# Expert bias added on the Vector engine from a broadcast copy, with a four-deep one-hot routing pipeline placed in buffers left free after attention

A Trainium2 kernel in raw Bass, reviewed for correctness before it was run.

## The reference

~~~python
import numpy as np
import jax
import jax.numpy as jnp
def _softmax(x, axis=-1):
    return jax.nn.softmax(x, axis=axis)
def _gelu(x):
    return jax.nn.gelu(x, approximate=True)
def _silu(x):
    return jax.nn.silu(x)
def _sigmoid(x):
    return jax.nn.sigmoid(x)
def _layernorm(x, axis=-1, eps=1e-05):
    m = jnp.mean(x, axis=axis, keepdims=True)
    v = jnp.var(x, axis=axis, keepdims=True)
    return (x - m) / jnp.sqrt(v + eps)
def _scatter_add(tgt, idx, src, axis=0):
    return tgt.at[idx].add(src)
def _segment_sum(src, seg, n):
    return jax.ops.segment_sum(src, seg, n)
kernel_name = 'mk_adj_ffn_d1_adj_r2_ca9358'
def setup_inputs(seed: int=0):
    np.random.seed(seed)
    _w = jnp.asarray
    def _rec_inputs():
        import jax
        import jax.numpy as jnp
        _gk = jax.random.key(seed)
        x = -0.0002928 + 1 * jax.random.normal(jax.random.fold_in(_gk, 1), (64, 128, 128), jnp.float32)
        _w = (1.0 + jnp.arange(128, dtype=jnp.float32)) ** (-0.5)
        _w = _w / _w.mean()
        _pij = jnp.clip(0.015625 * _w[:, None] * _w[None, :], 0.0, 1.0)
        _a = jax.random.uniform(jax.random.fold_in(_gk, 2), (64, 128, 128)) < _pij
        _af = _a.astype(jnp.float32)
        adj = _af
        return (x, adj)
    x, adj = _rec_inputs()
    def _L0_gnn_setup():
        import jax, jax.numpy as jnp
        import numpy as np
        ALPHA = 0.2
        NEG = -9000000000000000.0
        key = jax.random.key(seed)
        k1, k2, k3, k4 = jax.random.split(key, 4)
        B, N, F_in, F_out = (8, 1024, 128, 128)
        x = jax.random.normal(k1, (B, N, F_in), dtype=jnp.float32)
        adj = (jax.random.uniform(k2, (B, N, N)) < 0.05).astype(jnp.float32)
        W = jax.random.normal(k3, (F_in, F_out), jnp.float32) * (1.414 * np.sqrt(2.0 / (F_in + F_out)))
        a = jax.random.normal(k4, (2 * F_out, 1), jnp.float32) * (1.414 * np.sqrt(2.0 / (2 * F_out + 1)))
        return {'input': x, 'adj': adj, 'W': W, 'a': a}
    _L0_gnn_all = _L0_gnn_setup()
    _L0_gnn_in = {k: v for k, v in _L0_gnn_all.items() if k in ('W', 'a')}
    del _L0_gnn_all
    def _L0_ffn_setup():
        import jax, jax.numpy as jnp
        import numpy as np
        TOP_K = 2
        key = jax.random.key(seed)
        ks = jax.random.split(key, 4)
        B, L, D, H, E = (8, 2048, 128, 512, 8)
        s = 0.02
        return {'x': jax.random.normal(ks[0], (B, L, D), jnp.float32), 'Wg': jax.random.normal(ks[1], (D, E), jnp.float32) * s, 'bg': jnp.zeros((E,), jnp.float32), 'W1': jax.random.normal(ks[2], (E, D, H), jnp.float32) * s, 'b1': jnp.zeros((E, H), jnp.float32), 'W2': jax.random.normal(ks[3], (E, H, D), jnp.float32) * s, 'b2': jnp.zeros((E, D), jnp.float32)}
    _L0_ffn_all = _L0_ffn_setup()
    _L0_ffn_in = {k: v for k, v in _L0_ffn_all.items() if k in ('Wg', 'bg', 'W1', 'b1', 'W2', 'b2')}
    del _L0_ffn_all
    return {'x': x, 'adj': adj, 'L0_gnn_W': _L0_gnn_in['W'], 'L0_gnn_a': _L0_gnn_in['a'], 'L0_ffn_Wg': _L0_ffn_in['Wg'], 'L0_ffn_bg': _L0_ffn_in['bg'], 'L0_ffn_W1': _L0_ffn_in['W1'], 'L0_ffn_b1': _L0_ffn_in['b1'], 'L0_ffn_W2': _L0_ffn_in['W2'], 'L0_ffn_b2': _L0_ffn_in['b2']}
def reference(x, adj, L0_gnn_W, L0_gnn_a, L0_ffn_Wg, L0_ffn_bg, L0_ffn_W1, L0_ffn_b1, L0_ffn_W2, L0_ffn_b2):
    import jax
    import jax.numpy as jnp
    def _L0_gnn_ref(input, adj, W, a):
        import jax, jax.numpy as jnp
        import numpy as np
        ALPHA = 0.2
        NEG = -9000000000000000.0
        F_out = W.shape[1]
        h = input @ W
        a1 = a[:F_out, 0]
        a2 = a[F_out:, 0]
        s = jnp.einsum('bnf,f->bn', h, a1 + a2)
        e = jax.nn.leaky_relu(s, ALPHA)[:, :, None]
        logits = jnp.where(adj > 0, e, NEG)
        att = jax.nn.softmax(logits, axis=2)
        h_prime = jnp.einsum('bij,bjf->bif', att, h)
        return jax.nn.elu(h_prime)
    def _L0_ffn_ref(x, Wg, bg, W1, b1, W2, b2):
        import jax, jax.numpy as jnp
        import numpy as np
        TOP_K = 2
        B, L, D = x.shape
        E = W1.shape[0]
        xf = x.reshape(-1, D)
        gate_logits = xf @ Wg + bg
        top_w, top_i = jax.lax.top_k(gate_logits, TOP_K)
        top_w = jax.nn.softmax(top_w, axis=-1)
        w_dense = jnp.sum(jax.nn.one_hot(top_i, E, dtype=xf.dtype) * top_w[..., None], axis=1)
        out = jnp.zeros_like(xf)
        for e in range(E):
            h = jax.nn.gelu(xf @ W1[e] + b1[e], approximate=False)
            out = out + w_dense[:, e:e + 1] * (h @ W2[e] + b2[e])
        return out.reshape(B, L, D)
    x = x + _L0_gnn_ref(_layernorm(x, axis=-1), adj, L0_gnn_W, L0_gnn_a)
    x = x + _L0_ffn_ref(_layernorm(x, axis=-1), L0_ffn_Wg, L0_ffn_bg, L0_ffn_W1, L0_ffn_b1, L0_ffn_W2, L0_ffn_b2)
    return x
_drawn_inputs = setup_inputs
def setup_inputs(seed=0):
    import zlib
    import numpy as np
    out = dict(_drawn_inputs(seed))
    spreads = {'L0_ffn_bg': (0.0, 0.1), 'L0_ffn_b1': (0.0, 0.595), 'L0_ffn_b2': (0.0, 0.1)}
    factors = {}
    for name, (base, spread) in spreads.items():
        noise = np.random.default_rng([zlib.crc32(name.encode()), seed]).standard_normal(out[name].shape)
        drawn = base * np.exp(spread * noise) if base else spread * noise
        out[name] = jnp.asarray(drawn.astype(out[name].dtype))
    for name, factor in factors.items():
        out[name] = (out[name] * factor).astype(out[name].dtype)
    return out
~~~

## The kernel before

This version passed the check below.

Parts that the change does not touch are left out, as marked.

~~~python
from contextlib import ExitStack
import concourse.bass as bass
from concourse import mybir
ALU = mybir.AluOpType
ACT = mybir.ActivationFunctionType
AX = mybir.AxisListType
F32 = mybir.dt.float32
F32R = mybir.dt.float32r
BF16 = mybir.dt.bfloat16
I32 = mybir.dt.int32
P = 128
ALPHA = 0.2
NEG = -9000000000000000.0
EPS = 1e-5
LOW = -3.0e38
def gat_moe(nc, x, adj, W, a, Wg, bg, W1, b1, W2, b2, out):
    B, N, D = x.shape
    E, _, H = W1.shape
    T = B * N
    G = 4
    NB = B // G
    C = H // P
    K = 2
    SLOTS = -(-(T * K // P + E - 1) // 4) * 4
# ... lines 25 to 28 left out
    with ExitStack() as ctx:
        def sb(name, shape, dt=F32):
            return ctx.enter_context(nc.sbuf_tensor(name, shape, dt))
        def sem(name):
            return ctx.enter_context(nc.semaphore(name))
        tok_dram = nc.dram_tensor("tok_dram", (T, D), F32, kind="Internal").ap()
        y_dram = nc.dram_tensor("y_dram", (K * T + SLOTS * P, D), F32, kind="Internal").ap()
        b_dram = nc.dram_tensor("b_dram", (2, E * (H + D)), F32R, kind="Internal").ap()
        tok_store = tok_dram.rearrange("(b g n) d -> b n g d", g=G, n=N)
        y_load = y_dram[0:K * T, :].rearrange("(k b g n) d -> k b n g d", k=K, g=G, n=N)
        bank = [ctx.enter_context(nc.psum_tensor(f"bank{i}", [P, 512], F32)) for i in range(8)]
        ident = sb("ident", [P, P])
        ones = sb("ones", [P, P])
        lower = sb("lower", [P, P])
        ones_r = sb("ones_r", [2, P], F32R)
        w_gat_s = sb("w_gat_s", [P, D + 1])
        w_gat = w_gat_s[:, 0:D]
# ... lines 46 to 49 left out
        b_gate = sb("b_gate", [P, E])
        HALF = H // 2
        w_raw = sb("w_raw", [P, 2, 2, HALF])
        w1_hi = sb("w1_hi", [P, E, H], F32R)
        w1_lo = sb("w1_lo", [P, E, H], F32R)
        w2_hl = sb("w2_hl", [P, E, C, 2, D], F32R)
        BR = E * (H + D) // P
        b_raw = sb("b_raw", [BR, P])
        b_high = sb("b_high", [BR, P], F32R)
        b_low = sb("b_low", [BR, P], F32R)
        b_hl = sb("b_hl", [2, E * (H + D)], F32R)
        b1_hl = b_hl[:, 0:E * H].rearrange("p (e h) -> p e h", e=E)
        b2_hl = b_hl[:, E * H:E * (H + D)].rearrange("p (e d) -> p e d", e=E)
        x_all = sb("x_all", [P, B, D])
        x_ring = sb("x_ring", [P, 2, G, D])
        x2_ring = sb("x2_ring", [P, 2, G, D])
        adj_ring = sb("adj_ring", [P, 2, G, N])
        mask = sb("mask", [P, 2, G, N])
        stats = sb("stats", [P, G, 6])
# ... lines 69 to 98 left out
        GROUPS = K * B
# ... lines 100 to 104 left out
        QUAD = 4
        iota_q = sb("iota_q", [P, P, QUAD], BF16)
        iota_s = sb("iota_s", [P, SLOTS, QUAD], BF16)
        iota_sf = sb("iota_sf", [1, SLOTS])
        code = sb("code", [P, GROUPS], BF16)
        node = sb("node", [P, 1])
        pad_row = sb("pad_row", [P, SLOTS])
        reset = sb("reset", [P, E, B])
        first = sb("first", [P, 2, B])
        work = [t[:].rearrange("p g n -> p (g n)").rearrange("p (b e) -> p b e", b=B) for t in (xnT, xn2T)]
        key = sb("key", [P, K, B])
        chosen = xn[:].rearrange("p k g d -> p (k g d)").rearrange("p (k b e) -> p k b e", k=K, b=B)
        member, upto = [adj_ring[:, i].rearrange("p g n -> p (g n)").rearrange("p (e b) -> p e b", e=E) for i in range(2)]
        rows = sb("rows", [P, 6, E])
        rows_i = sb("rows_i", [P, 2, E], I32)
        pos = sb("pos", [P, GROUPS])
        pos_i = sb("pos_i", [P, 3, GROUPS], I32)
        pos_q = sb("pos_q", [P, GROUPS], BF16)
        pos_s = sb("pos_s", [P, GROUPS], BF16)
        gap = sb("gap", [P, B])
        gate = sb("gate", [P, K, B])
        past = h_sb[0:1].rearrange("p k g d -> p (k g d)")[:, 0:(E - 1) * SLOTS].rearrange("p (e s) -> p e s", e=E - 1)
        slot_e = sb("slot_e", [1, SLOTS])
        slot_expert = sb("slot_expert", [1, SLOTS], I32)
        hot_q = sb("hot_q", [P, 2, P, QUAD], BF16)
        hot_s = sb("hot_s", [P, 2, SLOTS, QUAD], BF16)
        hot_sv = sb("hot_sv", [P, 2, 2, SLOTS, QUAD], BF16)
        places = w_raw[:].rearrange("p r k h -> p (r k h)")[:, 0:6 * SLOTS].rearrange("p (k s) -> p k s", k=6)
        found, row = places[:, 0:2, :], places[:, 2:6, :]
        gather_row = sb("gather_row", [P, SLOTS], I32)
        y_row = sb("y_row", [P, SLOTS], I32)
        gidx = [sb(f"gidx{i}", [P, 1], I32) for i in range(4)]
        yidx = [sb(f"yidx{i}", [P, 1], I32) for i in range(4)]
        xg = [x_less1[:, i, :] for i in range(4)]
        xg_hi = sb("xg_hi", [P, 2, P], F32R)
        xg_lo = sb("xg_lo", [P, 2, P], F32R)
        hT_hi = sb("hT_hi", [P, 2, H], F32R)
        hT_lo = sb("hT_lo", [P, 2, H], F32R)
        y_sb = [exp_u[:, i, :] for i in range(4)]
        y_in = [xn, h_sb]
        x_in = [sem(f"x_in{i}") for i in range(2)]
        ring_in = [sem(f"ring_in{i}") for i in range(2)]
        x2_kept = [sem(f"x2_kept{i}") for i in range(2)]
        adj_in = [sem(f"adj_in{i}") for i in range(2)]
        const_in, b_in = sem("const_in"), sem("b_in")
        w_in = [sem(f"w_in{i}") for i in range(4)]
        made, made_i, made_c = sem("made"), sem("made_i"), sem("made_c")
        a_summed, wT_done, wT_copied, ws_done, ws_copied = (
            sem("a_summed"), sem("wT_done"), sem("wT_copied"), sem("ws_done"), sem("ws_copied"))
        w_high, w_low = sem("w_high"), sem("w_low")
        b_parted = [sem(f"b_parted{i}") for i in range(2)]
        b_high_made, b_low_made, b_joined = sem("b_high_made"), sem("b_low_made"), sem("b_joined")
        stat_step, rstd_step, normed = sem("stat_step"), sem("rstd_step"), sem("normed")
        xT_done, xT_copied = sem("xT_done"), sem("xT_copied")
        h_done, h_copied = sem("h_done"), sem("h_copied")
# ... lines 160 to 172 left out
        hot_coded, hot_used = sem("hot_coded"), sem("hot_used")
        hot_made, hot_scaled = sem("hot_made"), sem("hot_scaled")
        back_made, back2_made = sem("back_made"), sem("back2_made")
        elu_made, less1_made = sem("elu_made"), sem("less1_made")
        found_copied = sem("found_copied")
        experts_known = sem("experts_known")
        gidx_set, yidx_set = sem("gidx_set"), sem("yidx_set")
        gathered = [sem(f"gathered{i}") for i in range(4)]
        scattered = [sem(f"scattered{i}") for i in range(4)]
        gT_done, gT_high, gT_low = sem("gT_done"), sem("gT_high"), sem("gT_low")
        pre_done, gelu_done = sem("pre_done"), sem("gelu_done")
        hT_done, hT_high, hT_low_done = sem("hT_done"), sem("hT_high"), sem("hT_low_done")
        y_done, y_copied = sem("y_done"), sem("y_copied")
        y0_in = [sem(f"y0_in{i}") for i in range(2)]
        y1_in = [sem(f"y1_in{i}") for i in range(2)]
        first_added, both_added = sem("first_added"), sem("both_added")
        out_sent = [sem(f"out_sent{i}") for i in range(2)]
        HEAD, SOFT = 4, 11
        def attention_steps(eng, step):
            def at(i):
                step(i // 2, i % 2, lambda k: 0 <= i - k < NB)
            for i in range(6):
                at(i)
# ... lines 196 to 200 left out
        def batch(q, r, k):
            e = (r - k) % 2
            turn = q + (r - k - e) // 2
            return turn * 2 + e, e, turn
        def slot_steps(eng, step):
            def at(i):
                step(i // 4, i % 4, lambda k: 0 <= i - k < SLOTS)
            for i in range(8):
                at(i)
            with eng.Fori(2, SLOTS // 4) as q:
                for r in range(4):
                    step(q, r, lambda k: True)
            for i in range(SLOTS, SLOTS + 7):
                at(i)
        def slot(q, r, k):
            e = (r - k) % 4
            turn = q + (r - k - e) // 4
            return turn * 4 + e, e, turn
        def hot_steps(eng, step):
            step(0, 0, True, False)
            step(1, 1, False, False)
            with eng.Fori(1, GROUPS // QUAD // 2 - 1) as q:
                for r in range(2):
                    step(q * 2 + r, r, False, False)
            step(GROUPS // QUAD - 2, 0, False, False)
            step(GROUPS // QUAD - 1, 1, False, True)
        def wait(eng, semaphore, value):
            if not isinstance(value, int) or value > 0:
                eng.wait_ge(semaphore, value)
        def expert_of(t, e):
            return t[bass.ds(e, 1)].rearrange("o a b -> (o a) b")
        def one(t, e):
            v = t[:, bass.ds(e, 1)]
            return v.rearrange("p o h -> p (o h)") if len(v.shape) == 3 else v.rearrange("p o c k d -> p (o c) k d")
        def flat(ap):
            return ap.rearrange("p g d -> p (g d)")
        def some(t, j):
            return t[:, bass.ds(j * G, G), :]
# ... lines 239 to 242 left out
        def _(sp):
            def load(q, r, has):
                if has(0):
                    j, e, turn = batch(q, r, 0)
                    wait(sp, normed, j - 1)
                    sp.dma_start(x_ring[:, e], dram(x_dram, j)).then_inc(ring_in[e], 16)
                if has(5):
                    j, e, turn = batch(q, r, 5)
                    sp.wait_ge(normed2, j + 1)
                    sp.dma_start(dram(tok_store, j), xn2[:, e]).then_inc(tok_out[e], 16)
                    sp.dma_start(some(x_all, j), x2_ring[:, e]).then_inc(x2_kept[e], 16)
                if has(0):
                    j, e, turn = batch(q, r, 0)
                    wait(sp, x_in[e], turn * 16)
                    sp.dma_start(some(x_all, j), dram(x_dram, j)).then_inc(x_in[e], 16)
                    wait(sp, mask_made, j - 1)
                    sp.dma_start(adj_ring[:, e], dram(adj_dram, j)).then_inc(adj_in[e], 16)
                if has(0):
                    wait(sp, w_low, j - 1)
                    sp.dma_start(w_raw[:, e, 0, :], expert_of(W1, turn)[:, e * HALF:(e + 1) * HALF]
                                 ).then_inc(w_in[e], 16)
                    sp.dma_start(w_raw[:, e, 1, :].rearrange("p (c d) -> p c d", d=D),
                                 expert_of(W2, turn).rearrange("(c p) d -> p c d", p=P)[:, e * C // 2:(e + 1) * C // 2, :]
                                 ).then_inc(w_in[2 + e], 16)
            sp.dma_start(w_gat, W).then_inc(const_in, 16)
            for t in range(2):
                sp.dma_start(a_both[:, t:t + 1], a[t * D:(t + 1) * D, :]).then_inc(const_in, 16)
            sp.dma_start(w_gate[:], Wg).then_inc(const_in, 16)
            sp.dma_start(b_gate[:], bg.partition_broadcast(P)).then_inc(const_in, 16)
            attention_steps(sp, load)
            for e in range(2):
                sp.wait_ge(tok_out[e], 16 * NB // 2)
            sp.sem_inc(tokens_stored, 1)
            for e in range(4):
                sp.wait_ge(scattered[e], 16 * SLOTS // 4)
            def fetch(q, r):
                j = q * 2 + r
                wait(sp, both_added, j - 1)
                sp.dma_start(y_in[0][:, r, :, 0:D], y_load[0, bass.ds(j, 1)].rearrange("o n g d -> (o n) g d")).then_inc(y0_in[r], 16)
                sp.dma_start(y_in[1][:, r, :, 0:D], y_load[1, bass.ds(j, 1)].rearrange("o n g d -> (o n) g d")).then_inc(y1_in[r], 16)
            for r in range(2):
                fetch(0, r)
# ... lines 285 to 288 left out
        def _(pool):
# ... lines 290 to 317 left out
            last.then_inc(made_c, 1)
            def step(q, r, has):
                if has(0):
                    j, e, turn = batch(q, r, 0)
                    wait(pool, normed, j - 1)
                    pool.wait_ge(stat_step, 2 * j + 2)
                    pool.nop(nofuse=True)
                    pool.tensor_tensor(mv[:, e, :, 1], mv[:, e, :, 1], eps[:], ALU.add).then_inc(rstd_step, 1)
                    pool.wait_ge(rstd_step, 2 * j + 1)
                    pool.tensor_tensor(rstd[:, e, :], mv[:, e, :, 1], half[:], ALU.pow).then_inc(rstd_step, 1)
                if has(2):
# ... lines 329 to 331 left out
                    pool.tensor_tensor(x_less1[:], some(x_all, j), minus1[:, 0:1].unsqueeze(2).to_broadcast([P, G, D]),
                                       ALU.add).then_inc(less1_made, 1)
                if has(3):
                    j, e, turn = batch(q, r, 3)
                    wait(pool, normed2, j - 1)
                    pool.wait_ge(stat2_step, 2 * j + 2)
                    pool.tensor_tensor(mv2[:, e, :, 1], mv2[:, e, :, 1], eps[:], ALU.add).then_inc(rstd2_step, 1)
                    pool.wait_ge(rstd2_step, 2 * j + 1)
                    pool.tensor_tensor(rstd2[:, e, :], mv2[:, e, :, 1], half[:], ALU.pow).then_inc(rstd2_step, 1)
                if has(1):
# ... lines 342 to 344 left out
                    w2_part = slice(e * C // 2, (e + 1) * C // 2)
                    pool.tensor_tensor(one(w1_lo, turn)[:, w1_part], w_raw[:, e, 0, :],
                                       one(w1_hi, turn)[:, w1_part].bitcast(F32), ALU.subtract)
                    pool.tensor_tensor(one(w2_hl, turn)[:, w2_part, 1, :], w_raw[:, e, 1, :].rearrange("p (c d) -> p c d", d=D),
                                       one(w2_hl, turn)[:, w2_part, 0, :].bitcast(F32), ALU.subtract).then_inc(w_low, 1)
            attention_steps(pool, step)
            pool.wait_ge(b_high_made, 1)
            pool.tensor_tensor(b_low[:], b_raw[:], b_high[:].bitcast(F32), ALU.subtract).then_inc(b_low_made, 1)
            pool.wait_ge(b_low_made, 1)
            pool.dma_start(b_dram[0].rearrange("(r p) -> r p", p=P), b_high[:]).then_inc(b_parted[0], 16)
            pool.dma_start(b_dram[1].rearrange("(r p) -> r p", p=P), b_low[:]).then_inc(b_parted[1], 16)
            pool.wait_ge(b_parted[0], 16)
            pool.wait_ge(b_parted[1], 16)
            pool.dma_start(b_hl[:], b_dram).then_inc(b_joined, 16)
            def step(q, r, has):
                if has(0):
                    j, e, turn = slot(q, r, 0)
                    pool.wait_ge(gidx_set, j + 1)
                    wait(pool, gT_done, j - 3)
                    pool.nop(nofuse=True)
                    pool.indirect_dma_start(xg[e], None, tok_dram, bass.IndirectOffsetOnAxis(ap=gidx[e][:], axis=0)
                                            ).then_inc(gathered[e], 16)
                if has(6):
                    j, e, turn = slot(q, r, 6)
                    pool.wait_ge(yidx_set, j + 1)
                    pool.wait_ge(y_copied, j + 1)
                    pool.nop(nofuse=True)
                    pool.indirect_dma_start(y_dram, bass.IndirectOffsetOnAxis(ap=yidx[e][:], axis=0), y_sb[e], None
                                            ).then_inc(scattered[e], 16)
            pool.wait_ge(tokens_stored, 1)
            slot_steps(pool, step)
        @block.scalar
        def _(act):
            b1_rows = b1.rearrange("e (c p) -> (e c) p", p=P)
            act.dma_start(b_raw[0:E * C, :], b1_rows).then_inc(b_in, 16)
            act.dma_start(b_raw[E * C:BR, :], b2).then_inc(b_in, 16)
            act.wait_ge(wT_done, 1)
            act.activation(w_gatT[:], bank[0][:, 0:P], ACT.Copy).then_inc(wT_copied, 1)
            act.wait_ge(ws_done, 1)
            act.activation(w_gat_s[:, D:D + 1], bank[1][:, 0:1], ACT.Copy).then_inc(ws_copied, 1)
            def step(q, r, has):
                if has(2):
                    j, e, turn = batch(q, r, 2)
# ... lines 388 to 395 left out
                if has(1):
# ... lines 397 to 399 left out
                    for g in range(G):
                        last = act.activation(xn[:, e, g, :], x_ring[:, e, g, :], ACT.Identity,
                                              bias=back[:, e, g:g + 1], scale=rstd[:, e, g:g + 1])
                    last.then_inc(normed, 1)
                if has(1):
                    j, e, turn = batch(q, r, 1)
# ... lines 406 to 408 left out
                if has(4):
# ... lines 410 to 413 left out
                    for g in range(G):
                        last = act.activation(xn2[:, e, g, :], x2_ring[:, e, g, :], ACT.Identity,
                                              bias=back2[:, e, g:g + 1], scale=rstd2[:, e, g:g + 1])
                    last.then_inc(normed2, 1)
                if has(2):
                    j, e, turn = batch(q, r, 2)
# ... lines 420 to 431 left out
                if has(0):
                    j, e, turn = batch(q, r, 0)
                    act.wait_ge(w_in[e], turn * 16 + 16)
                    act.activation(one(w1_hi, turn)[:, e * HALF:(e + 1) * HALF], w_raw[:, e, 0, :], ACT.Copy)
                    act.wait_ge(w_in[2 + e], turn * 16 + 16)
                    act.activation(one(w2_hl, turn)[:, e * C // 2:(e + 1) * C // 2, 0, :],
                                   w_raw[:, e, 1, :].rearrange("p (c d) -> p c d", d=D), ACT.Copy).then_inc(w_high, 1)
                if has(4):
                    j, e, turn = batch(q, r, 4)
                    act.wait_ge(x2T_done, j + 1)
                    wait(act, logit_done, j)
                    act.activation(xn2T[:].rearrange("p g n -> p (g n)"), bank[2][:], ACT.Copy).then_inc(x2T_copied, 1)
            attention_steps(act, step)
            act.wait_ge(b_in, 32)
            act.activation(b_high[:], b_raw[:], ACT.Copy).then_inc(b_high_made, 1)
            act.wait_ge(gap_made, 1)
            act.activation(gap[:], gap[:], ACT.Exp).then_inc(gap_exp, 1)
            def hot(n, r, first, last):
                act.wait_ge(hot_made, n + 1)
                wait(act, hot_used, n - 1)
                act.activation(hot_sv[:, r, 1].rearrange("p s g -> p (s g)"), hot_s[:, r].rearrange("p s g -> p (s g)"),
                               ACT.Copy, scale=node[:]).then_inc(hot_scaled, 1)
            hot_steps(act, hot)
            act.wait_ge(hot_used, GROUPS // QUAD)
            act.wait_ge(w_low, NB)
            act.activation(found.rearrange("p a s -> p (a s)"), bank[0][:, 0:2 * SLOTS], ACT.Copy).then_inc(found_copied, 1)
            def step(q, r, has):
                if has(3):
                    j, e, turn = slot(q, r, 3)
                    act.wait_ge(gT_done, j + 1)
                    wait(act, pre_done, j - 1)
                    act.activation(xg_hi[:, e % 2], bank[e % 2][:, 0:P], ACT.Copy).then_inc(gT_high, 1)
                if has(4):
                    j, e, turn = slot(q, r, 4)
                    act.wait_ge(pre_done, j + 1)
                    wait(act, hT_done, j - 1)
                    act.activation(act_h[:, e % 2], bank[2 + e % 2][:], ACT.Gelu).then_inc(gelu_done, 1)
                if has(5):
                    j, e, turn = slot(q, r, 5)
                    act.wait_ge(hT_done, j + 1)
                    wait(act, y_done, j - 1)
                    act.activation(hT_hi[:, e % 2], bank[4 + e % 2][:], ACT.Copy).then_inc(hT_high, 1)
            slot_steps(act, step)
            def send(q, r):
                j = q * 2 + r
                act.wait_ge(both_added, j + 1)
                wait(act, out_sent[r], q * 16)
                act.dma_start(dram(out_dram, j), some(x_all, j)).then_inc(out_sent[r], 16)
            for r in range(2):
                send(0, r)
            with act.Fori(1, NB // 2) as q:
                for r in range(2):
                    send(q, r)
            for r in range(2):
                act.wait_ge(out_sent[r], 16 * NB // 2)
        @block.vector
        def _(dve):
            dve.wait_ge(const_in, 80)
            dve.tensor_tensor(a_sum[:], a_both[:, 0:1], a_both[:, 1:2], ALU.add).then_inc(a_summed, 1)
            def step(q, r, has):
                head, tail = [], []
                if has(2):
# ... lines 494 to 548 left out
                if has(5):
                    j5, e5, turn5 = batch(q, r, 5)
                    dve.wait_ge(logit_done, j5 + 1)
                    dve.tensor_tensor(some(logits, j5), bank[2][:, 0:G * E].rearrange("p (g e) -> p g e", g=G),
                                      b_gate[:].unsqueeze(1).to_broadcast([P, G, E]), ALU.add).then_inc(logit_copied, 1)
                if has(3):
                    j3, e3, turn3 = batch(q, r, 3)
# ... lines 556 to 559 left out
                if has(0):
                    dve.wait_ge(adj_in[e0], turn0 * 16 + 16)
                    wait(dve, att_done, j0 - 1)
                    dve.tensor_scalar(mask[:, e0], adj_ring[:, e0], 0.0, None, ALU.is_gt).then_inc(mask_made, 1)
                if has(3):
                    dve.wait_ge(elu_made, j3 + 1)
                    wait(dve, x2_kept[e3], turn3 * 16)
                    wait(dve, normed2, j3 - 1)
                    dve.scalar_tensor_tensor(flat(x2_ring[:, e3]), bank[5 + e3][:], 0.0, flat(xe[:]), ALU.max, ALU.add
                                             ).then_inc(x2_done, 1)
                if has(0):
                    dve.wait_ge(mask_made, j0 + 1)
                    dve.tensor_reduce(edges[:, e0, 0, :], mask[:, e0], AX.X, ALU.add).then_inc(counted, 1)
                if has(3):
                    dve.wait_ge(x2_done, j3 + 1)
# ... lines 575 to 594 left out
            def link(instruction):
                done[0] += 1
                instruction.then_inc(route, 1)
                dve.wait_ge(route, done[0])
            def over_experts(ap):
                return ap.unsqueeze(2).to_broadcast([P, B, E])
            rev_all = rev[:].unsqueeze(1).to_broadcast([P, B, E])
            dve.wait_ge(made_c, 1)
            dve.wait_ge(logit_copied, NB)
            source = logits[:]
            for k in range(K):
# ... lines 606 to 610 left out
                if k == 0:
                    link(dve.scalar_tensor_tensor(work[1].rearrange("p b e -> p (b e)"), chosen[:, 0].rearrange("p b e -> p (b e)"),
                                                  LOW, logits[:].rearrange("p b e -> p (b e)"), ALU.mult, ALU.add))
                    source = work[1]
            dve.tensor_tensor(gap[:], first[:, 1, :], first[:, 0, :], ALU.subtract).then_inc(gap_made, 1)
            link(dve.tensor_tensor(member, chosen[:, 0].rearrange("p b e -> p e b"), chosen[:, 1].rearrange("p b e -> p e b"), ALU.add))
            dve.tensor_tensor_scan(upto.rearrange("p e b -> p (e b)"), reset[:].rearrange("p e b -> p (e b)"),
                                   member.rearrange("p e b -> p (e b)"), 0.0, ALU.mult, ALU.add).then_inc(totals, 1)
            dve.wait_ge(totals, 1)
            dve.wait_ge(counts, 1)
# ... lines 621 to 633 left out
            link(dve.tensor_scalar(pos_i[:, 2, :], pos_i[:, 0, :], 7, None, ALU.logical_shift_right))
            link(dve.tensor_copy(pos_q[:], pos_i[:, 1, :]))
            dve.tensor_copy(pos_s[:], pos_i[:, 2, :]).then_inc(pos_made, 1)
            dve.wait_ge(pos_made, 1)
            def hot(n, r, first, last):
                def per(t, width):
                    return t[:, bass.ds(n * QUAD, QUAD)].unsqueeze(1).to_broadcast([P, width, QUAD])
                wait(dve, hot_used, n - 1)
                wait(dve, hot_scaled, n - 1)
                dve.tensor_tensor(hot_s[:, r], iota_s[:], per(pos_s, SLOTS), ALU.is_equal).then_inc(hot_made, 1)
                dve.tensor_tensor(hot_q[:, r], iota_q[:], per(pos_q, P), ALU.is_equal)
                dve.wait_ge(hot_made, n + 1)
                dve.tensor_tensor(hot_sv[:, r, 0], hot_s[:, r], per(code, SLOTS), ALU.mult).then_inc(hot_coded, 1)
            hot_steps(dve, hot)
            link(dve.tensor_tensor(past, iota_sf[:].unsqueeze(1).to_broadcast([1, E - 1, SLOTS]),
                                   rows[0:1, 1, 0:E - 1].unsqueeze(2).to_broadcast([1, E - 1, SLOTS]), ALU.is_ge))
            link(dve.tensor_reduce(slot_e[:], past.rearrange("p e s -> p s e"), AX.X, ALU.add))
            dve.tensor_copy(slot_expert[:], slot_e[:]).then_inc(experts_known, 1)
            dve.wait_ge(found_copied, 1)
            codes, nodes = found[:, 0, :], found[:, 1, :]
            link(dve.scalar_tensor_tensor(row[:, 0, :], codes, float(P), nodes, ALU.mult, ALU.add))
            link(dve.tensor_scalar(row[:, 1, :], codes, 0.0, None, ALU.is_equal))
            link(dve.tensor_tensor(row[:, 2, :], row[:, 1, :], pad_row[:], ALU.mult))
            link(dve.scalar_tensor_tensor(y_row[:], row[:, 0, :], float(-B * P), row[:, 2, :], ALU.add, ALU.add))
            link(dve.tensor_scalar(row[:, 3, :], codes, float(2 * B), float(-B * P), ALU.is_ge, ALU.mult))
            link(dve.tensor_tensor(row[:, 3, :], row[:, 3, :], row[:, 0, :], ALU.add))
            link(dve.tensor_scalar(gather_row[:], row[:, 3, :], float(-B * P), 0.0, ALU.add, ALU.max))
            dve.wait_ge(gap_exp, 1)
            link(dve.tensor_scalar(gate[:, 1, :], gap[:], 1.0, None, ALU.add))
            link(dve.reciprocal(gate[:, 0, :], gate[:, 1, :]))
            link(dve.tensor_tensor(gate[:, 1, :], gap[:], gate[:, 0, :], ALU.mult))
            def step(q, r, has):
                if has(0):
                    j, e, turn = slot(q, r, 0)
                    wait(dve, gathered[e], turn * 16)
                    dve.tensor_copy(gidx[e][:], gather_row[:, bass.ds(j, 1)]).then_inc(gidx_set, 1)
                if has(6):
                    j, e, turn = slot(q, r, 6)
                    wait(dve, scattered[e], turn * 16)
                    dve.tensor_copy(yidx[e][:], y_row[:, bass.ds(j, 1)]).then_inc(yidx_set, 1)
                if has(3):
                    j, e, turn = slot(q, r, 3)
                    dve.wait_ge(gT_high, j + 1)
                    dve.tensor_tensor(xg_lo[:, e % 2], bank[e % 2][:, 0:P], xg_hi[:, e % 2].bitcast(F32), ALU.subtract
                                      ).then_inc(gT_low, 1)
                if has(5):
                    j, e, turn = slot(q, r, 5)
                    dve.wait_ge(hT_high, j + 1)
                    dve.tensor_tensor(hT_lo[:, e % 2], bank[4 + e % 2][:], hT_hi[:, e % 2].bitcast(F32), ALU.subtract
                                      ).then_inc(hT_low_done, 1)
                if has(6):
                    j, e, turn = slot(q, r, 6)
                    dve.wait_ge(y_done, j + 1)
                    dve.tensor_reduce(y_sb[e], bank[6 + e % 2][:, 0:2 * D].rearrange("p (a d) -> p d a", a=2),
                                      AX.X, ALU.add).then_inc(y_copied, 1)
            slot_steps(dve, step)
            with dve.Fori(0, NB // 2) as q:
# ... lines 691 to 702 left out
        def _(pe):
            pe.wait_ge(made_c, 1)
            pe.wait_ge(const_in, 80)
            pe.transpose(bank[0][:, 0:P], w_gat, ident[:]).then_inc(wT_done, 1)
            pe.wait_ge(wT_copied, 1)
            pe.wait_ge(a_summed, 1)
            pe.matmul(bank[1][:, 0:1], w_gatT[:], a_sum[:], start=True, stop=True).then_inc(ws_done, 1)
            pe.wait_ge(ws_copied, 1)
            def step(q, r, has):
                if has(5):
                    j, e, turn = batch(q, r, 5)
# ... lines 714 to 717 left out
                if has(1):
                    j, e, turn = batch(q, r, 1)
                    pe.wait_ge(normed, j + 1)
                    wait(pe, xT_copied, j)
                    for g in range(G):
# ... lines 723 to 739 left out
                if has(4):
                    j, e, turn = batch(q, r, 4)
                    pe.wait_ge(normed2, j + 1)
                    wait(pe, logit_copied, j)
                    for g in range(G):
                        last = pe.transpose(bank[2][:, g * N:(g + 1) * N], xn2[:, e, g, :], ident[:])
                    last.then_inc(x2T_done, 1)
                if has(2):
# ... lines 748 to 753 left out
                    last.then_inc(u_done, 1)
            attention_steps(pe, step)
            pe.wait_ge(totals, 1)
            pe.matmul(bank[7][:, 0:E], lower[:], upto[:, :, B - 1], start=True, stop=True)
            pe.matmul(bank[7][:, 8:8 + E], ones[:], upto[:, :, B - 1], start=True, stop=True).then_inc(counts, 1)
            def hot(n, r, first, last):
                pe.wait_ge(hot_coded, n + 1)
                pe.wait_ge(hot_scaled, n + 1)
                for g in range(QUAD):
                    mm = pe.matmul(bank[0][:, 0:2 * SLOTS], hot_q[:, r, :, g], hot_sv[:, r].rearrange("p a s g -> p (a s) g")[:, :, g],
                                   start=first and g == 0, stop=last and g == QUAD - 1)
                mm.then_inc(hot_used, 1)
            hot_steps(pe, hot)
            pe.wait_ge(experts_known, 1)
            pe.wait_ge(w_low, NB)
            pe.wait_ge(b_joined, 16)
            pe.wait_ge(found_copied, 1)
            expert_reg = [pe.alloc_register(f"expert{i}") for i in range(4)]
            def expert_in(e):
                return pe.snap(expert_reg[e], min_val=0, max_val=E - 1)
            def step(q, r, has):
                if r % 2 == 0 and has(4):
                    j, e, turn = slot(q, r, 4)
                    pe.load(expert_reg[e:e + 2], slot_expert[0:1, bass.ds(j, 2)])
                if has(3):
                    j, e, turn = slot(q, r, 3)
                    pe.wait_ge(gathered[e], turn * 16 + 16)
                    wait(pe, gT_low, j - 1)
                    pe.transpose(bank[e % 2][:, 0:P], xg[e], ident[:]).then_inc(gT_done, 1)
                if has(4):
                    j, e, turn = slot(q, r, 4)
                    expert = expert_in(e)
                    wait(pe, gelu_done, j - 1)
                    pre = bank[2 + e % 2][:]
                    pe.matmul(pre, ones_r[:], b1_hl[:, bass.ds(expert, 1), :], start=True, stop=False)
                    pe.wait_ge(gT_low, j + 1)
                    pe.matmul(pre, xg_hi[:, e % 2], w1_hi[:, bass.ds(expert, 1), :], start=False, stop=False)
                    pe.matmul(pre, xg_hi[:, e % 2], w1_lo[:, bass.ds(expert, 1), :], start=False, stop=False)
                    pe.matmul(pre, xg_lo[:, e % 2], w1_hi[:, bass.ds(expert, 1), :], start=False, stop=True).then_inc(pre_done, 1)
                if has(5):
                    j, e, turn = slot(q, r, 5)
                    pe.wait_ge(gelu_done, j + 1)
                    wait(pe, hT_low_done, j - 1)
                    for c in range(C):
                        last = pe.transpose(bank[4 + e % 2][:, c * P:(c + 1) * P], act_h[:, e % 2, c * P:(c + 1) * P], ident[:])
                    last.then_inc(hT_done, 1)
                if has(6):
                    j, e, turn = slot(q, r, 6)
# ... lines 802 to 805 left out
                    for c in range(C):
                        pe.matmul(y[:, 0:2 * D], hT_hi[:, e % 2, c * P:(c + 1) * P],
                                  w2_hl[:, bass.ds(expert, 1), c, :, :], start=(c == 0), stop=False)
                        pe.matmul(y[:, 0:D], hT_lo[:, e % 2, c * P:(c + 1) * P],
                                  w2_hl[:, bass.ds(expert, 1), c, 0, :], start=False, stop=False)
                    pe.matmul(y[:, 0:D], ones_r[:], b2_hl[:, bass.ds(expert, 1), :], start=False, stop=True).then_inc(y_done, 1)
            slot_steps(pe, step)
_INS = ['x', 'adj', 'L0_gnn_W', 'L0_gnn_a', 'L0_ffn_Wg', 'L0_ffn_bg', 'L0_ffn_W1', 'L0_ffn_b1', 'L0_ffn_W2', 'L0_ffn_b2']
def kernel(**inputs):
# ... lines 815 to 820 left out
    for name in _INS:
        a = _np.ascontiguousarray(inputs[name])
        arrays[f"in_{name}_dram"] = a
        args.append(nc.dram_tensor(f"in_{name}_dram", a.shape, _mybir.dt.from_np(a.dtype), kind="ExternalInput").ap())
    shape = inputs['x'].shape
    args.append(nc.dram_tensor("out_0_dram", shape, _mybir.dt.float32, kind="ExternalOutput").ap())
# ... lines 827 to 830 left out
~~~

## The change

The change takes the `b1` matmul out of the expert loop. `b1` is broadcast once into `b1_wide`, the Vector engine adds the chosen expert's row while it evacuates PSUM into `act_h`, and the Scalar engine applies Gelu in place; only `b2` keeps the high/low split. The routing one-hot pipeline goes from two buffers to four. To pay for the space, the one-hots use `x_ring`, `w_raw` and `x2_ring`, `places` moves to `adj_ring`, and `member`/`upto` move to `h_sb`.

~~~diff
--- before.py
+++ after.py
@@ -32,9 +32,9 @@
         def sem(name):
             return ctx.enter_context(nc.semaphore(name))
         tok_dram = nc.dram_tensor("tok_dram", (T, D), F32, kind="Internal").ap()
         y_dram = nc.dram_tensor("y_dram", (K * T + SLOTS * P, D), F32, kind="Internal").ap()
-        b_dram = nc.dram_tensor("b_dram", (2, E * (H + D)), F32R, kind="Internal").ap()
+        b_dram = nc.dram_tensor("b_dram", (2, E * D), F32R, kind="Internal").ap()
         tok_store = tok_dram.rearrange("(b g n) d -> b n g d", g=G, n=N)
         y_load = y_dram[0:K * T, :].rearrange("(k b g n) d -> k b n g d", k=K, g=G, n=N)
         bank = [ctx.enter_context(nc.psum_tensor(f"bank{i}", [P, 512], F32)) for i in range(8)]
         ident = sb("ident", [P, P])
@@ -52,15 +52,13 @@
         w_raw = sb("w_raw", [P, 2, 2, HALF])
         w1_hi = sb("w1_hi", [P, E, H], F32R)
         w1_lo = sb("w1_lo", [P, E, H], F32R)
         w2_hl = sb("w2_hl", [P, E, C, 2, D], F32R)
-        BR = E * (H + D) // P
-        b_raw = sb("b_raw", [BR, P])
-        b_high = sb("b_high", [BR, P], F32R)
-        b_low = sb("b_low", [BR, P], F32R)
-        b_hl = sb("b_hl", [2, E * (H + D)], F32R)
-        b1_hl = b_hl[:, 0:E * H].rearrange("p (e h) -> p e h", e=E)
-        b2_hl = b_hl[:, E * H:E * (H + D)].rearrange("p (e d) -> p e d", e=E)
+        b1_wide = sb("b1_wide", [P, E, H])
+        b_raw = sb("b_raw", [E, D])
+        b_high = sb("b_high", [E, D], F32R)
+        b_low = sb("b_low", [E, D], F32R)
+        b2_hl = sb("b2_hl", [2, E, D], F32R)
         x_all = sb("x_all", [P, B, D])
         x_ring = sb("x_ring", [P, 2, G, D])
         x2_ring = sb("x2_ring", [P, 2, G, D])
         adj_ring = sb("adj_ring", [P, 2, G, N])
@@ -113,9 +111,9 @@
         first = sb("first", [P, 2, B])
         work = [t[:].rearrange("p g n -> p (g n)").rearrange("p (b e) -> p b e", b=B) for t in (xnT, xn2T)]
         key = sb("key", [P, K, B])
         chosen = xn[:].rearrange("p k g d -> p (k g d)").rearrange("p (k b e) -> p k b e", k=K, b=B)
-        member, upto = [adj_ring[:, i].rearrange("p g n -> p (g n)").rearrange("p (e b) -> p e b", e=E) for i in range(2)]
+        member, upto = [h_sb[:, i].rearrange("p g d -> p (g d)")[:, 0:E * B].rearrange("p (e b) -> p e b", e=E) for i in range(2)]
         rows = sb("rows", [P, 6, E])
         rows_i = sb("rows_i", [P, 2, E], I32)
         pos = sb("pos", [P, GROUPS])
         pos_i = sb("pos_i", [P, 3, GROUPS], I32)
@@ -125,12 +123,17 @@
         gate = sb("gate", [P, K, B])
         past = h_sb[0:1].rearrange("p k g d -> p (k g d)")[:, 0:(E - 1) * SLOTS].rearrange("p (e s) -> p e s", e=E - 1)
         slot_e = sb("slot_e", [1, SLOTS])
         slot_expert = sb("slot_expert", [1, SLOTS], I32)
-        hot_q = sb("hot_q", [P, 2, P, QUAD], BF16)
-        hot_s = sb("hot_s", [P, 2, SLOTS, QUAD], BF16)
-        hot_sv = sb("hot_sv", [P, 2, 2, SLOTS, QUAD], BF16)
-        places = w_raw[:].rearrange("p r k h -> p (r k h)")[:, 0:6 * SLOTS].rearrange("p (k s) -> p k s", k=6)
+        HOT = 4
+        x_free = x_ring[:].bitcast(BF16).rearrange("p r g d -> p (r g d)")
+        w_free = w_raw[:].bitcast(BF16).rearrange("p r k h -> p (r k h)")
+        x2_free = x2_ring[:].bitcast(BF16).rearrange("p r g d -> p (r g d)")
+        hot_q = [x2_free[:, i * P * QUAD:(i + 1) * P * QUAD].rearrange("p (c g) -> p c g", g=QUAD) for i in range(HOT)]
+        hot_s = [t[:, i * SLOTS * QUAD:(i + 1) * SLOTS * QUAD].rearrange("p (s g) -> p s g", g=QUAD)
+                 for t in (x_free, w_free) for i in range(2)]
+        hot_sv = sb("hot_sv", [P, HOT, 2, SLOTS, QUAD], BF16)
+        places = adj_ring[:].rearrange("p r g n -> p (r g n)")[:, 0:6 * SLOTS].rearrange("p (k s) -> p k s", k=6)
         found, row = places[:, 0:2, :], places[:, 2:6, :]
         gather_row = sb("gather_row", [P, SLOTS], I32)
         y_row = sb("y_row", [P, SLOTS], I32)
         gidx = [sb(f"gidx{i}", [P, 1], I32) for i in range(4)]
@@ -145,9 +148,9 @@
         x_in = [sem(f"x_in{i}") for i in range(2)]
         ring_in = [sem(f"ring_in{i}") for i in range(2)]
         x2_kept = [sem(f"x2_kept{i}") for i in range(2)]
         adj_in = [sem(f"adj_in{i}") for i in range(2)]
-        const_in, b_in = sem("const_in"), sem("b_in")
+        const_in, b_in, b1_in = sem("const_in"), sem("b_in"), sem("b1_in")
         w_in = [sem(f"w_in{i}") for i in range(4)]
         made, made_i, made_c = sem("made"), sem("made_i"), sem("made_c")
         a_summed, wT_done, wT_copied, ws_done, ws_copied = (
             sem("a_summed"), sem("wT_done"), sem("wT_copied"), sem("ws_done"), sem("ws_copied"))
@@ -180,8 +183,9 @@
         gathered = [sem(f"gathered{i}") for i in range(4)]
         scattered = [sem(f"scattered{i}") for i in range(4)]
         gT_done, gT_high, gT_low = sem("gT_done"), sem("gT_high"), sem("gT_low")
         pre_done, gelu_done = sem("pre_done"), sem("gelu_done")
+        biased = sem("biased")
         hT_done, hT_high, hT_low_done = sem("hT_done"), sem("hT_high"), sem("hT_low_done")
         y_done, y_copied = sem("y_done"), sem("y_copied")
         y0_in = [sem(f"y0_in{i}") for i in range(2)]
         y1_in = [sem(f"y1_in{i}") for i in range(2)]
@@ -216,15 +220,16 @@
             e = (r - k) % 4
             turn = q + (r - k - e) // 4
             return turn * 4 + e, e, turn
         def hot_steps(eng, step):
-            step(0, 0, True, False)
-            step(1, 1, False, False)
-            with eng.Fori(1, GROUPS // QUAD // 2 - 1) as q:
-                for r in range(2):
-                    step(q * 2 + r, r, False, False)
-            step(GROUPS // QUAD - 2, 0, False, False)
-            step(GROUPS // QUAD - 1, 1, False, True)
+            QUADS = GROUPS // QUAD
+            for r in range(HOT):
+                step(r, r, r == 0, False)
+            with eng.Fori(1, QUADS // HOT - 1) as q:
+                for r in range(HOT):
+                    step(q * HOT + r, r, False, False)
+            for r in range(HOT):
+                step(QUADS - HOT + r, r, False, r == HOT - 1)
         def wait(eng, semaphore, value):
             if not isinstance(value, int) or value > 0:
                 eng.wait_ge(semaphore, value)
         def expert_of(t, e):
@@ -269,8 +274,10 @@
                 sp.dma_start(a_both[:, t:t + 1], a[t * D:(t + 1) * D, :]).then_inc(const_in, 16)
             sp.dma_start(w_gate[:], Wg).then_inc(const_in, 16)
             sp.dma_start(b_gate[:], bg.partition_broadcast(P)).then_inc(const_in, 16)
             attention_steps(sp, load)
+            sp.dma_start(b1_wide[:].rearrange("p e h -> p (e h)"), b1.rearrange("e h -> (e h)").partition_broadcast(P)
+                         ).then_inc(b1_in, 16)
             for e in range(2):
                 sp.wait_ge(tok_out[e], 16 * NB // 2)
             sp.sem_inc(tokens_stored, 1)
             for e in range(4):
@@ -350,13 +357,13 @@
             attention_steps(pool, step)
             pool.wait_ge(b_high_made, 1)
             pool.tensor_tensor(b_low[:], b_raw[:], b_high[:].bitcast(F32), ALU.subtract).then_inc(b_low_made, 1)
             pool.wait_ge(b_low_made, 1)
-            pool.dma_start(b_dram[0].rearrange("(r p) -> r p", p=P), b_high[:]).then_inc(b_parted[0], 16)
-            pool.dma_start(b_dram[1].rearrange("(r p) -> r p", p=P), b_low[:]).then_inc(b_parted[1], 16)
+            pool.dma_start(b_dram[0].rearrange("(e d) -> e d", d=D), b_high[:]).then_inc(b_parted[0], 16)
+            pool.dma_start(b_dram[1].rearrange("(e d) -> e d", d=D), b_low[:]).then_inc(b_parted[1], 16)
             pool.wait_ge(b_parted[0], 16)
             pool.wait_ge(b_parted[1], 16)
-            pool.dma_start(b_hl[:], b_dram).then_inc(b_joined, 16)
+            pool.dma_start(b2_hl[:].rearrange("p e d -> p (e d)"), b_dram).then_inc(b_joined, 16)
             def step(q, r, has):
                 if has(0):
                     j, e, turn = slot(q, r, 0)
                     pool.wait_ge(gidx_set, j + 1)
@@ -374,11 +381,9 @@
             pool.wait_ge(tokens_stored, 1)
             slot_steps(pool, step)
         @block.scalar
         def _(act):
-            b1_rows = b1.rearrange("e (c p) -> (e c) p", p=P)
-            act.dma_start(b_raw[0:E * C, :], b1_rows).then_inc(b_in, 16)
-            act.dma_start(b_raw[E * C:BR, :], b2).then_inc(b_in, 16)
+            act.dma_start(b_raw[:], b2).then_inc(b_in, 16)
             act.wait_ge(wT_done, 1)
             act.activation(w_gatT[:], bank[0][:, 0:P], ACT.Copy).then_inc(wT_copied, 1)
             act.wait_ge(ws_done, 1)
             act.activation(w_gat_s[:, D:D + 1], bank[1][:, 0:1], ACT.Copy).then_inc(ws_copied, 1)
@@ -441,37 +446,35 @@
                     act.wait_ge(x2T_done, j + 1)
                     wait(act, logit_done, j)
                     act.activation(xn2T[:].rearrange("p g n -> p (g n)"), bank[2][:], ACT.Copy).then_inc(x2T_copied, 1)
             attention_steps(act, step)
-            act.wait_ge(b_in, 32)
+            act.wait_ge(b_in, 16)
             act.activation(b_high[:], b_raw[:], ACT.Copy).then_inc(b_high_made, 1)
             act.wait_ge(gap_made, 1)
             act.activation(gap[:], gap[:], ACT.Exp).then_inc(gap_exp, 1)
             def hot(n, r, first, last):
                 act.wait_ge(hot_made, n + 1)
-                wait(act, hot_used, n - 1)
-                act.activation(hot_sv[:, r, 1].rearrange("p s g -> p (s g)"), hot_s[:, r].rearrange("p s g -> p (s g)"),
+                wait(act, hot_used, n - HOT + 1)
+                act.activation(hot_sv[:, r, 1].rearrange("p s g -> p (s g)"), hot_s[r].rearrange("p s g -> p (s g)"),
                                ACT.Copy, scale=node[:]).then_inc(hot_scaled, 1)
             hot_steps(act, hot)
             act.wait_ge(hot_used, GROUPS // QUAD)
-            act.wait_ge(w_low, NB)
             act.activation(found.rearrange("p a s -> p (a s)"), bank[0][:, 0:2 * SLOTS], ACT.Copy).then_inc(found_copied, 1)
             def step(q, r, has):
                 if has(3):
                     j, e, turn = slot(q, r, 3)
                     act.wait_ge(gT_done, j + 1)
                     wait(act, pre_done, j - 1)
                     act.activation(xg_hi[:, e % 2], bank[e % 2][:, 0:P], ACT.Copy).then_inc(gT_high, 1)
-                if has(4):
-                    j, e, turn = slot(q, r, 4)
-                    act.wait_ge(pre_done, j + 1)
-                    wait(act, hT_done, j - 1)
-                    act.activation(act_h[:, e % 2], bank[2 + e % 2][:], ACT.Gelu).then_inc(gelu_done, 1)
                 if has(5):
                     j, e, turn = slot(q, r, 5)
                     act.wait_ge(hT_done, j + 1)
                     wait(act, y_done, j - 1)
                     act.activation(hT_hi[:, e % 2], bank[4 + e % 2][:], ACT.Copy).then_inc(hT_high, 1)
+                if has(4):
+                    j, e, turn = slot(q, r, 4)
+                    act.wait_ge(biased, j + 1)
+                    act.activation(act_h[:, e % 2], act_h[:, e % 2], ACT.Gelu).then_inc(gelu_done, 1)
             slot_steps(act, step)
             def send(q, r):
                 j = q * 2 + r
                 act.wait_ge(both_added, j + 1)
@@ -637,14 +640,18 @@
             dve.wait_ge(pos_made, 1)
             def hot(n, r, first, last):
                 def per(t, width):
                     return t[:, bass.ds(n * QUAD, QUAD)].unsqueeze(1).to_broadcast([P, width, QUAD])
-                wait(dve, hot_used, n - 1)
-                wait(dve, hot_scaled, n - 1)
-                dve.tensor_tensor(hot_s[:, r], iota_s[:], per(pos_s, SLOTS), ALU.is_equal).then_inc(hot_made, 1)
-                dve.tensor_tensor(hot_q[:, r], iota_q[:], per(pos_q, P), ALU.is_equal)
+                wait(dve, hot_used, n - HOT + 1)
+                dve.tensor_tensor(hot_s[r], iota_s[:], per(pos_s, SLOTS), ALU.is_equal).then_inc(hot_made, 1)
+                dve.tensor_tensor(hot_q[r], iota_q[:], per(pos_q, P), ALU.is_equal)
                 dve.wait_ge(hot_made, n + 1)
-                dve.tensor_tensor(hot_sv[:, r, 0], hot_s[:, r], per(code, SLOTS), ALU.mult).then_inc(hot_coded, 1)
+                dve.tensor_tensor(hot_sv[:, r, 0], hot_s[r], per(code, SLOTS), ALU.mult).then_inc(hot_coded, 1)
+            for e in range(2):
+                dve.wait_ge(x2_kept[e], 16 * NB // 2)
+            dve.wait_ge(normed2, NB)
+            dve.wait_ge(w_low, NB)
+            dve.wait_ge(normed, NB)
             hot_steps(dve, hot)
             link(dve.tensor_tensor(past, iota_sf[:].unsqueeze(1).to_broadcast([1, E - 1, SLOTS]),
                                    rows[0:1, 1, 0:E - 1].unsqueeze(2).to_broadcast([1, E - 1, SLOTS]), ALU.is_ge))
             link(dve.tensor_reduce(slot_e[:], past.rearrange("p e s -> p s e"), AX.X, ALU.add))
@@ -661,22 +668,35 @@
             dve.wait_ge(gap_exp, 1)
             link(dve.tensor_scalar(gate[:, 1, :], gap[:], 1.0, None, ALU.add))
             link(dve.reciprocal(gate[:, 0, :], gate[:, 1, :]))
             link(dve.tensor_tensor(gate[:, 1, :], gap[:], gate[:, 0, :], ALU.mult))
+            expert_reg = [dve.alloc_register(f"bias_of{i}") for i in range(4)]
+            dve.wait_ge(b1_in, 16)
             def step(q, r, has):
+                if r % 2 == 0 and has(4):
+                    j, e, turn = slot(q, r, 4)
+                    dve.load(expert_reg[e:e + 2], slot_expert[0:1, bass.ds(j, 2)])
+                if has(3):
+                    j, e, turn = slot(q, r, 3)
+                    dve.wait_ge(gT_high, j + 1)
+                    dve.tensor_tensor(xg_lo[:, e % 2], bank[e % 2][:, 0:P], xg_hi[:, e % 2].bitcast(F32), ALU.subtract
+                                      ).then_inc(gT_low, 1)
                 if has(0):
                     j, e, turn = slot(q, r, 0)
                     wait(dve, gathered[e], turn * 16)
                     dve.tensor_copy(gidx[e][:], gather_row[:, bass.ds(j, 1)]).then_inc(gidx_set, 1)
                 if has(6):
                     j, e, turn = slot(q, r, 6)
                     wait(dve, scattered[e], turn * 16)
                     dve.tensor_copy(yidx[e][:], y_row[:, bass.ds(j, 1)]).then_inc(yidx_set, 1)
-                if has(3):
-                    j, e, turn = slot(q, r, 3)
-                    dve.wait_ge(gT_high, j + 1)
-                    dve.tensor_tensor(xg_lo[:, e % 2], bank[e % 2][:, 0:P], xg_hi[:, e % 2].bitcast(F32), ALU.subtract
-                                      ).then_inc(gT_low, 1)
+                if has(4):
+                    j, e, turn = slot(q, r, 4)
+                    expert = dve.snap(expert_reg[e], min_val=0, max_val=E - 1)
+                    dve.wait_ge(pre_done, j + 1)
+                    wait(dve, hT_done, j - 1)
+                    dve.tensor_tensor(act_h[:, e % 2], bank[2 + e % 2][:],
+                                      b1_wide[:, bass.ds(expert, 1), :].rearrange("p o h -> p (o h)"), ALU.add
+                                      ).then_inc(biased, 1)
                 if has(5):
                     j, e, turn = slot(q, r, 5)
                     dve.wait_ge(hT_high, j + 1)
                     dve.tensor_tensor(hT_lo[:, e % 2], bank[4 + e % 2][:], hT_hi[:, e % 2].bitcast(F32), ALU.subtract
@@ -759,9 +779,9 @@
             def hot(n, r, first, last):
                 pe.wait_ge(hot_coded, n + 1)
                 pe.wait_ge(hot_scaled, n + 1)
                 for g in range(QUAD):
-                    mm = pe.matmul(bank[0][:, 0:2 * SLOTS], hot_q[:, r, :, g], hot_sv[:, r].rearrange("p a s g -> p (a s) g")[:, :, g],
+                    mm = pe.matmul(bank[0][:, 0:2 * SLOTS], hot_q[r][:, :, g], hot_sv[:, r].rearrange("p a s g -> p (a s) g")[:, :, g],
                                    start=first and g == 0, stop=last and g == QUAD - 1)
                 mm.then_inc(hot_used, 1)
             hot_steps(pe, hot)
             pe.wait_ge(experts_known, 1)
@@ -782,13 +802,12 @@
                     pe.transpose(bank[e % 2][:, 0:P], xg[e], ident[:]).then_inc(gT_done, 1)
                 if has(4):
                     j, e, turn = slot(q, r, 4)
                     expert = expert_in(e)
-                    wait(pe, gelu_done, j - 1)
+                    wait(pe, biased, j - 1)
                     pre = bank[2 + e % 2][:]
-                    pe.matmul(pre, ones_r[:], b1_hl[:, bass.ds(expert, 1), :], start=True, stop=False)
                     pe.wait_ge(gT_low, j + 1)
-                    pe.matmul(pre, xg_hi[:, e % 2], w1_hi[:, bass.ds(expert, 1), :], start=False, stop=False)
+                    pe.matmul(pre, xg_hi[:, e % 2], w1_hi[:, bass.ds(expert, 1), :], start=True, stop=False)
                     pe.matmul(pre, xg_hi[:, e % 2], w1_lo[:, bass.ds(expert, 1), :], start=False, stop=False)
                     pe.matmul(pre, xg_lo[:, e % 2], w1_hi[:, bass.ds(expert, 1), :], start=False, stop=True).then_inc(pre_done, 1)
                 if has(5):
                     j, e, turn = slot(q, r, 5)
~~~

## The check

The check is the build for the chip, then a run in the instruction-level simulator with its race detector on. The run must end, and the outputs must be finite and agree with the reference within bounds. The ways it can end:

A. it passes
B. a data race: two accesses to the same memory (SBUF, PSUM or DRAM) that nothing orders, a PSUM bank conflict among them
C. a semaphore race: a wait that different increments can meet, or an increment or clear that is not ordered with a wait and can change what the wait sees
D. deadlock or hang: instructions wait on each other for ever, whether the build finds the cycle, the simulator stops, or the run times out
E. NaN or inf turns up in an output or on the way
F. wrong values: finite, but they differ from the reference by more than the check allows
G. a read of memory that was never written or still holds another tile's data, or an access out of bounds
H. the build refuses the kernel: no space, an operand or instruction that the hardware rules do not allow, or a check of the builder such as low-precision accumulation
I. the chip stops the program with an error

## The review, before the run

Sizes used: B=64, NB=16, E=8, H=512, SLOTS=136, GROUPS=128, so 32 quads.

**Reused buffers, the main risk.**
- `hot_s[0..1]` lie in `x_ring`: 2·544 = 1088 of 2048 bf16 elements. The old guard for refilling `x_ring` is `wait(sp, normed, j - 1)`. The Vector engine now waits `normed` ≥ 16, the full count. Safe.
- `hot_s[2..3]` lie in `w_raw`, guarded by `dve.wait_ge(w_low, NB)`. That is the semaphore the SP refill uses. Safe.
- `hot_q` fills `x2_ring` exactly: 4·512 = 2048. Its readers are the `x2_kept` DMAs, the `normed2` activations and the Vector engine itself. Eight DMAs per parity give 128, which equals `16 * NB // 2`; `normed2` reaches 16. Safe.
- `places` needs 816 of the 1024 floats of `adj_ring`. ACT writes `found` after `hot_used` ≥ 32. The chain PE, `hot_coded`, DVE puts that after the last mask read, so dropping ACT's `w_low` wait is right. PE keeps its own `w_low` wait.
- `member`/`upto` need 512 floats of each half of `h_sb`. DVE writes them after `logit_copied` ≥ 16. That follows the last attention read of `h_sb` through `u_done`, x2 and `logit_done`.
- `past` overlaps `upto`, but DVE has waited `counts` and finished the positions before writing it.

**Hot pipeline.**
- The trips are 0..3, then q=1..6 giving 4..27, then 28..31: 32 in all. `start` is set only at n=0 and `stop` only at n=31.
- Reuse of slot r waits `hot_used` ≥ n−3, so step n−4 is finished.
- The removed DVE wait on `hot_scaled` is covered: PE waits `hot_scaled` ≥ n−3 before step n−4's matmuls, whose completion raises `hot_used`. ACT's read of `hot_s[r]` is therefore done.
- The smallest wait value in the loop is 4−3 = 1.

**Expert loop, step i.**
- PE writes slot i−4 into bank 2/3 after `biased` ≥ i−5, so DVE has read slot i−6 from that bank. The first w1 matmul now carries `start=True`.
- DVE writes `act_h` after `pre_done` ≥ i−3 and `hT_done` ≥ i−5. PE has then transposed slot i−6, which itself required that slot's `gelu_done`.
- ACT waits `biased` ≥ i−3, and PE's transpose waits `gelu_done`. Both accesses to `act_h` are ordered.
- The new ACT order 3, 5, 4 closes no cycle. Stage 5 needs PE's transpose of slot i−5, which needs the Gelu from ACT's step i−1. DVE's bias add needs PE stage 4, which needs only `gT_low` of slot i−4 and an older `biased`.
- Moving DVE's index copies behind stage 3 delays only the gather of slot i, first used at step i+3.

**Expert registers on DVE.** Loads at even r fill the pair for slots i−4 and i−3. Each pair lasts four steps and is read within two, and the last pair is slots 134 and 135. `slot_expert` is written by DVE with no direct wait on `experts_known`. Several later `link` waits on the same in-order engine come before the first load. The kernel already relies on later completion covering earlier work: `hot_q` has no increment of its own.

**Bias loads.** `b_in` now counts one DMA against a wait of 16. `b1_in` is 16 against 16. `b_dram`, `b_high` and `b2_hl` all hold 1024 elements per part, and `b_joined` is still waited by PE.

**Operands and numerics.** The bias add has one PSUM and one SBUF input with 512 columns each. The bias stays full fp32, and the Gelu input is unchanged up to rounding. Every reused region is written before it is read.

**Least trusted place: capacity and views.**
- The old `b_hl` took 20480 bytes per partition; `b1_wide` plus `b2_hl` take 16384 + 4096, the same.
- Dropping `hot_q` and `hot_s` frees 4224 bytes, and `hot_sv` grows by 4352. The net is +128 bytes.
- The total looks near the limit, and the Trainium skill's "SBUF — State Buffer" page gives about 208 KiB usable. Declarations left out here prevent an exact sum.
- The fp32-to-bf16 `bitcast` changes element size, unlike the F32R casts already present. The views are contiguous and the slices 4-byte aligned.

Chances: A 82%, B 5%, C 1%, D 2%, E 1%, F 2%, G 1%, H 5%, I 1%.

Forecast: A.

## The result

The version passed the check.

## Why

The run shows that the build, the race detector and the numeric comparison all accepted the version. The reasons below come from the code. No run with a guard left out is shown, so every "would" is not run.

**One-hots in `x2_ring`.** `hot_q` fills `x2_ring` exactly, 4·128·4 = 2048 bf16 elements. The last readers from attention are the ACT normalisations and SP's copy into `x_all`. DVE holds `dve.wait_ge(x2_kept[e], 16 * NB // 2)`; with NB = 16 each parity issues 8 DMAs of 16, so 128 is the full count. This guard carries weight, because nothing shown on the path to `logit_copied` waits for the last `x2_kept` DMAs. Without it, DVE could overwrite rows that SP was still copying.

**One-hots in `w_raw` and `x_ring`.** `hot_s` is written after `dve.wait_ge(w_low, NB)` and `dve.wait_ge(normed, NB)`. These are the semaphores SP already used before refilling the same rings, now taken at their last value of 16.

**Four slots without the `hot_scaled` wait.** For step n, DVE waits `hot_used` ≥ n−3, so the matmuls of step n−4 are done. PE had waited for `hot_scaled` ≥ n−3 before those matmuls, through `pe.wait_ge(hot_scaled, n + 1)`. ACT's read of the old `hot_s[r]` is therefore done too. A wait one lower would have let DVE rewrite a slot that PE or ACT could still be reading.

**`places` in `adj_ring`.** ACT writes `found` after `hot_used` reaches 32. PE reaches that only after DVE's `hot_coded`, and DVE issues it after its own mask reads of `adj_ring`. ACT's old `w_low` wait is unnecessary, since `found` has left `w_raw`.

**PSUM banks 2 and 3.** DVE, not ACT, now empties them, and PE's wait moved with the reader: `wait(pe, biased, j - 1)`. Before slot j, slot j−2 in that bank has been read.

**`act_h`.** DVE is now its first writer, so the `hT_done` wait moved from ACT to DVE, and slot j−2 has been transposed. ACT's in-place Gelu follows `biased`, and PE's transpose follows `gelu_done`.

**The first matmul of the group.** Removing the bias matmul removed the old `start=True`, and the `w1_hi` matmul took it over. Had it stayed False, old `has_written` bits would have let the sum add onto earlier contents, as the Trainium skill's "PSUM — Partial Sum Buffer" page describes. On a chip, wrong values would be expected.

**Progress.** PE's stage 4 at step i needs `gT_low` of slot i−4, made by DVE one step earlier. ACT's stage 5 needs a transpose that depends on the Gelu from ACT's previous step. In the lines shown, PE waits only on earlier steps, and the other engines' waits within a step lead back to PE's work or to DVE's index copies, so no cycle is found there.

**Bias.** The register pair is loaded at even r, and the last pair is slots 134 and 135. `b1_wide` has the same expert-major order as `b1`, and DVE waits `b1_in` for 16.

**Space.** The bias tensors take the same bytes per partition as before, and the one-hot tensors cost 128 bytes more. The build shows that this fits.

**Not settled.** The margins of space and error are not printed. The result also does not show whether `slot_expert` reaches DVE's register load through a link the detector checks or through in-order execution alone.

## On a chip

The pass does not settle on silicon DVE's register load from `slot_expert`: in code order the writing `tensor_copy` increments `experts_known`, but DVE does not wait on it before the load and relies on later `link` waits. The Trainium skill's "VectorE: DVE Perf Modes" page says that the pipeline drain alone does not make a same-engine read-after-write safe and that a semaphore or one intervening op removed the stale read; its cases are engine operands, not register loads. No chip run is shown.

## The review in hindsight

The forecast of A was right. The deciding step was taking each borrowed buffer in turn and matching its last reader to a wait at the full count, then closing the removed `hot_scaled` wait through PE: "PE waits `hot_scaled` ≥ n−3 before step n−4's matmuls, whose completion raises `hot_used`." Following the bank and `act_h` waits to their new engines closed the other likely race.

There are two small weaknesses. It listed the guards before `hot_steps` as equals, though `normed2` is already implied once `logit_copied` reaches 16, while `x2_kept` is not implied by anything shown. It also settled the `slot_expert` load partly by likeness to `hot_q`, which is an engine operand, while the load fills a register. It did cite the intervening `link` waits, and the run did not contradict it.

Naming capacity as the least trusted place was reasonable with declarations left out, and its +128 byte count agrees with the printed shapes.

## What to carry to other kernels

When a later phase borrows a buffer from an earlier one, list every last reader, DMA copies out included, and check that the new writer waits on each at its full count unless another wait already implies it. When evacuation of a PSUM bank moves to another engine, move the waits with the reader and the first writer. When the first matmul of an accumulation group is removed, make sure its start flag passes to the next one. For a dropped wait, check that the hazard it guarded is gone or that a remaining wait reaches the same completion, and follow that chain with step numbers.
